# A change to a kernel

A Trainium2 kernel in raw Bass. Each change is traced through the code before it is run; then its result is given, and at the end why.

## The kernel

This version passes the check below. Parts that the changes do not touch are left out, as marked.

~~~python
from contextlib import ExitStack
import numpy as np
import concourse.bass as bass
from concourse import mybir
F32 = mybir.dt.float32
F32R = mybir.dt.float32r
ALU = mybir.AluOpType
ACT = mybir.ActivationFunctionType
AX = mybir.AxisListType
RMAX = bass.bass_isa.ReduceOp.max
P = 128
NB = 8
HID = 512
KT = HID // P
TOK = NB * P
HALF = TOK // 2
G = 4
NE = 8
RANK = 32
LN_EPS = 1e-5
class Attention:
    def __init__(self, name, kv_heads, hd, sources, bias, kv0, q0, o0, halves, tail=None):
        self.name, self.kv_heads, self.hd, self.sources, self.bias = name, kv_heads, hd, sources, bias
        self.kv0, self.q0, self.o0 = kv0, q0, o0
        self.halves = halves
        self.keys = sources * P
        self.scale = float(1.0 / np.sqrt(hd))
        self.score_banks = self.keys * G // 512
        self.q_uses = G * 2
        self.kv_uses = sources * 4
        self.proj = self.q_uses + self.kv_uses
        self.evacs = self.proj // 2
        self.v_groups = sources
        self.tiles = 3 if hd == 96 else G
        self.double = sources == 1
        self.q_steps = [(4, 5), (), (6, 7)] if sources == 2 else [(4,), (5,), (6, 7)]
        early = min(self.kv_uses, 6)
        self.ahead = [("kv", u) for u in range(early)] + [("q", u) for u in range(4)]\
            + [("kv", u) for u in range(early, self.kv_uses)]
        n = len(self.ahead)
        self.ahead_steps = [self.ahead[:n // 2], self.ahead[n // 2:n * 3 // 4], self.ahead[n * 3 // 4:]]
        order = []
        for b in range(NB):
            if b == 2:
                order += [("q", u) for u in self.q_steps[2]]
            order += [("s", b)] * self.score_banks
            if b < 2:
                order += [("q", u) for u in self.q_steps[b]]
        order += self.ahead
        assert len(order) % 4 == 0
        own = order[:-len(self.ahead)]
        if tail:
            at = own.index(("s", 5)) + self.score_banks
            own = own[:at] + tail
        self.orders = {False: order, True: own}
        self.bank = {use: order.index(use) % 4 for use in order}
        self.last_bank = {use: own.index(use) % 4 for use in own}
    def score_bank(self, b, last):
        return (self.last_bank if last else self.bank)["s", b]
    def place(self, kind, u):
        return self.ahead.index((kind, u)) if (kind, u) in self.ahead else len(self.ahead) + u - 4
    def projected(self, it, kind, u):
        return it * self.proj + self.place(kind, u) + 1
    def evacuated(self, it, kind, u):
        return it * self.evacs + self.place(kind, u) // 2 + 1
    def wait_bank(self, pe, S, it, kind, n, q_drained=-1, last=False, drained=None):
# ... lines 67 to 92 left out
        self.o_hi_done = sem(f"{prefix}_o_hi_done")
        self.o_lo_done = sem(f"{prefix}_o_lo_done")
# ... lines 95 to 100 left out
    def __init__(self, sem, prefix, bufs, banks):
        self.bufs = bufs
        self.banks = banks
        self.stat = sem(f"{prefix}_stat")
        self.var = sem(f"{prefix}_var")
        self.rstd = sem(f"{prefix}_rstd")
        self.shift = sem(f"{prefix}_shift")
        self.xn = sem(f"{prefix}_xn")
        self.t = sem(f"{prefix}_t")
        self.hi = sem(f"{prefix}_hi")
        self.lo = sem(f"{prefix}_lo")
# ... lines 112 to 155 left out
def build_program(nc, A, out):
    L0 = Attention("L0", 4, 96, 2, False, kv0=0, q0=0, o0=0, halves=0,
                   tail=[("x", 0), ("x", 1), ("s", 6), ("s", 6), ("s", 7), ("s", 7), ("x", 2), ("x", 3),
                         ("lin", 0), ("lin", 1), ("x", 4), ("x", 5)])
# ... lines 160 to 164 left out
    EXPERT = L0.kv_heads
    UP = EXPERT + 1
    FC2 = L0.kv_heads
    DOWN = FC2 + 1
    F1_A = L1.kv0 + L1.kv_heads
    F1_W = L1.q0 + L1.kv_heads
    with ExitStack() as ctx:
        def sb(name, shape, dt=F32, stack=ctx):
            return stack.enter_context(nc.sbuf_tensor(name, shape, dt))
        def sem(name):
            return ctx.enter_context(nc.semaphore(name))
# ... lines 176 to 185 left out
        o_hi, o_lo = sb("o_hi", [P, 2048], F32R), sb("o_lo", [P, 2048], F32R)
# ... lines 187 to 217 left out
        with ExitStack() as st:
            ZH = RANK + NE
# ... lines 220 to 227 left out
            AC = HALF // P
# ... lines 229 to 234 left out
            HI, LO, AGAIN = slice(0, RANK), slice(RANK, 2 * RANK), slice(2 * RANK, 3 * RANK)
            b3 = sb("b3", [3 * RANK, HID], F32R, st)
            zp3 = sb("zp3", [3 * RANK, TOK], F32R, st)
        work = ctx.enter_context(nc.psum_tensor("work", [P, 4, 512], F32))
        pt = ctx.enter_context(nc.psum_tensor("pt", [P, 2, 512], F32))
        ov = ctx.enter_context(nc.psum_tensor("ov", [P, 512], F32))
        yb = ctx.enter_context(nc.psum_tensor("yb", [P, 512], F32))
        y2 = [yb, ov]
        logitsT = relu[:, :, :].rearrange("p a t -> p (a t)")
        d2 = [ov[:, :], pt[:, 1, :]]
        def o_buf(L, part, b):
            if L.double and b % 2:
                return (pT_hi, pT_lo)[part][:, 1, :].rearrange("p (g q) -> p g q", g=G)
            return (oT_hi, oT_lo)[part][:, :, :]
        ov_heads = ov[:, :].rearrange("p (g q) -> p g q", g=G)
        def o_parts(L):
            if L.tiles == G:
                return [((slice(0, L.hd),), (slice(0, L.hd),))]
            third = L.hd // 3
            return [((slice(0, L.hd), slice(0, 3)), (slice(0, L.hd), slice(0, 3)))]\
                + [((slice(L.hd, P), t), (slice(third * t, third * (t + 1)), 3)) for t in range(3)]
        def y_buf(L, b):
            return pt[:, 1, :] if L.double and b % 2 else yb[:, :]
        def xn_buf(n, b):
            if n.bufs == 2:
                return relu[:, b % 2, :]
            if n is N[0]:
                return prob[:, b // 2 % 2, b % 2 * HID:(b % 2 + 1) * HID]
            return vT[:, b % 4 * HID:(b % 4 + 1) * HID]
        def x_bank(n, b):
            if n is N[0]:
                return (pt[:, 0, :], pt[:, 1, :], ov[:, :], yb[:, :])[b % 4]
            return pt[:, b % 2, :] if n is N[2] else work[:, n.banks[b], :]
# ... lines 268 to 275 left out
        o_loaded, o_hi_done, o_lo_done = sem("o_loaded"), sem("o_hi_done"), sem("o_lo_done")
# ... lines 277 to 281 left out
        S0, S1 = AttentionSems(sem, "L0"), AttentionSems(sem, "L1")
        N = [NormSems(sem, "ln0", 4, ()),
# ... lines 284 to 286 left out
        NA = NormSems(sem, "ln_acc", NB, ())
# ... lines 288 to 292 left out
        def _(sp):
            def load(raw, src, loaded, lo_done, n):
                sp.wait_ge(lo_done, n)
                sp.dma_start(raw, src).then_inc(loaded, 16)
            sp.dma_start(kv_raw[:, 0:768], A["l0_kv"][0]).then_inc(kv_loaded, 16)
            for k in range(KT):
                sp.dma_start(qT[:, k, :], A["ctxT"][:, k, :]).then_inc(c_loaded[k], 16)
            sp.dma_start(x[:, 0:4, :], A["x"][0:4].rearrange("b t d -> t b d")).then_inc(x_loaded[0], 16)
            sp.dma_start(ident[:, :], A["ident"]).then_inc(const_loaded, 16)
            sp.dma_start(gate_raw[:, :, :], A["gate"]).then_inc(const_loaded, 16)
            sp.dma_start(q_raw[:, 0:1536], A["l0_q"][0]).then_inc(q_loaded, 16)
            sp.dma_start(x[:, 4:8, :], A["x"][4:8].rearrange("b t d -> t b d")).then_inc(x_loaded[1], 16)
            sp.dma_start(o_raw[:, 0:1536], A["l0_o"][0]).then_inc(o_loaded, 16)
            sp.dma_start(bo_bc[:, :], A["bo"]).then_inc(bo_loaded, 16)
            with sp.Fori(1, L0.kv_heads) as it:
                load(kv_raw[:, 0:768], A["l0_kv"][it], kv_loaded, kv_lo_done, it)
                load(q_raw[:, 0:1536], A["l0_q"][it], q_loaded, q_lo_done, it)
                load(o_raw[:, 0:1536], A["l0_o"][it], o_loaded, o_lo_done, it)
            load(kv_raw[:, 0:1024], A["fc1"], kv_loaded, kv_lo_done, FC1)
            load(q_raw[:, 0:512], A["expert"], q_loaded, q_lo_done, EXPERT)
            load(o_raw[:, 0:1024], A["fc2"], o_loaded, o_lo_done, FC2)
            sp.wait_ge(S0.y_done, L0.kv_heads * NB)
            sp.wait_ge(S0.o_lo_done, L0.kv_heads * NB)
            sp.dma_start(gamma[:, :], A["gamma"]).then_inc(ffn0_loaded, 16)
            sp.dma_start(beta[:, :], A["beta"]).then_inc(ffn0_loaded, 16)
            load(q_raw[:, :], A["up"][0], q_loaded, q_lo_done, UP)
            load(o_raw[:, :], A["down"][0], o_loaded, o_lo_done, DOWN)
            load(q_raw[:, :], A["up"][1], q_loaded, q_lo_done, UP + 1)
            load(kv_raw[:, 0:1030], A["l1_kv"][0], kv_loaded, kv_lo_done, L1.kv0)
            load(o_raw[:, :], A["down"][1], o_loaded, o_lo_done, DOWN + 1)
            load(q_raw[:, :], A["l1_q"][0], q_loaded, q_lo_done, L1.q0)
            load(o_raw[:, :], A["l1_o"][0], o_loaded, o_lo_done, L1.o0)
            with sp.Fori(1, L1.kv_heads) as it:
                load(kv_raw[:, 0:1030], A["l1_kv"][it], kv_loaded, kv_lo_done, it + L1.kv0)
                load(q_raw[:, :], A["l1_q"][it], q_loaded, q_lo_done, it + L1.q0)
                load(o_raw[:, :], A["l1_o"][it], o_loaded, o_lo_done, it + L1.o0)
            load(kv_raw[:, 0:KT * ZH], A["A"], kv_loaded, kv_lo_done, F1_A)
            load(q_raw[:, :], A["W"], q_loaded, q_lo_done, F1_W)
            sp.wait_ge(S1.scores_done, L1.kv_heads * NB)
            for dst, src in ((limes, "LiMEs"), (pick, "pick"), (b_bc, "b"), (z_bias, "z_bias")):
                sp.dma_start(dst[:, :], A[src]).then_inc(ffn1_loaded, 16)
            for rows in (HI, LO, AGAIN):
                sp.dma_start(b_raw[rows, :], A["Bmat"]).then_inc(ffn1_loaded, 16)
            for b in range(NB):
                sp.wait_ge(f1.done, b + 1)
                sp.dma_start(out[b], x[:, b, :]).then_inc(out_stored, 16)
            sp.wait_ge(out_stored, 16 * NB)
        @block.tensor
        def _(pe):
            def product(dst, pairs, first=True, last=True):
                n = len(pairs)
                for k, ((l_hi, l_lo), (r_hi, r_lo)) in enumerate(pairs):
                    pe.matmul(dst, l_hi, r_hi, start=first and k == 0, stop=False)
                    pe.matmul(dst, l_hi, r_lo, start=False, stop=False)
                    mm = pe.matmul(dst, l_lo, r_hi, start=False, stop=last and k == n - 1)
                return mm
            def weights(hi, lo, width, at, n):
                return [(hi[:, k * width + at:k * width + at + n], lo[:, k * width + at:k * width + at + n])
                        for k in range(KT)]
            def columns(hi, lo, at, n):
                return [(hi[:, k, at:at + n], lo[:, k, at:at + n]) for k in range(KT)]
# ... lines 354 to 373 left out
            def transpose_v(L, S, it, g):
                if g:
                    pe.wait_ge(S.v_lo_done, it * L.v_groups + g)
                else:
                    pe.wait_ge(S.dve_evac, L.evacuated(it, "kv", 3))
                    if L.double:
                        pe.wait_ge(S.max_done, it * NB + 1)
                for j in range(8):
                    mm = pe.transpose(pt[:, j // 4, j % 4 * P:j % 4 * P + L.hd],
                                      vT[0:L.hd, (8 * g + j) * P:(8 * g + j + 1) * P], ident[0:L.hd, 0:L.hd])
                mm.then_inc(S.vt_done, 1)
            def scores(L, S, it, b, norm=None):
                if b == 0:
                    pe.wait_ge(S.act_evac, it * L.evacs + len(L.ahead) // 2)
                    pe.wait_ge(S.dve_evac, it * L.evacs + len(L.ahead) // 2)
                if b == 4:
                    pe.wait_ge(S.act_evac, L.evacuated(it, "q", 6))
                    pe.wait_ge(S.dve_evac, L.evacuated(it, "q", 7))
                L.wait_bank(pe, S, it, "s", b, 7 if b == 4 else -1, norm is not None, norm and {"x": norm.lo})
                bank = L.score_bank(b, norm is not None)
                dst = work[:, bank:bank + L.score_banks, :].rearrange("p a (g k) -> p (a g) k", k=L.keys)
                for g in range(G):
                    mm = pe.matmul(dst[:, g, :], qT[0:L.hd, g, b * P:(b + 1) * P],
                                   kT[0:L.hd, b * L.keys:(b + 1) * L.keys], start=True, stop=True)
                mm.then_inc(S.scores_done, 1)
            def transpose_p(L, S, it, b):
                pe.wait_ge(S.norm_done, it * NB + (b + 1))
                if b == 0:
                    pe.wait_ge(S.v_lo_done, (it + 1) * L.v_groups)
                for c in range(L.sources):
                    for g in range(G):
                        mm = pe.transpose(pt[:, c, g * P:(g + 1) * P],
                                          prob[:, b % 2, g * L.keys + c * P:g * L.keys + (c + 1) * P],
                                          ident[:, :])
                    mm.then_inc(S.pt_done, 1)
            def values(L, S, it, b):
                if b:
                    pe.wait_ge(S.o_lo_done, it * NB + b)
                for c in range(L.sources):
                    pe.wait_ge(S.pt_lo_done, (it * NB + b) * L.sources + (c + 1))
                    at = (c * NB + b) * L.hd
                    mm = product(ov[0:L.hd, :], [((v_hi[:, at:at + L.hd], v_lo[:, at:at + L.hd]),
                                                  (pT_hi[:, c, :], pT_lo[:, c, :]))], c == 0, c == L.sources - 1)
                mm.then_inc(S.pv_done, 1)
            def output(L, S, it, b, tiles=None):
                tiles = tiles or range(L.tiles)
                if tiles[0] == 0:
                    if b == 0:
                        pe.wait_ge(o_lo_done, it + (L.o0 + 1))
                    before = 2 if L.double else 1
                    if b >= before:
                        pe.wait_ge(S.y_added, it * NB + (b + 1 - before))
                    pe.wait_ge(S.o_lo_done, it * NB + (b + 1))
                mm = product(y_buf(L, b), [((o_buf(L, 0, b)[:, g, :], o_buf(L, 1, b)[:, g, :]),
                                            (o_hi[:, g * HID:(g + 1) * HID], o_lo[:, g * HID:(g + 1) * HID]))
                                           for g in tiles], tiles[0] == 0, tiles[-1] == L.tiles - 1)
                if tiles[-1] == L.tiles - 1:
                    mm.then_inc(S.y_done, 1)
            def attention_head(L, S, it, norm=None):
                if L.v_groups == 2:
                    transpose_v(L, S, it, 0)
                for i in range(NB + 3):
                    if i < 2:
                        scores(L, S, it, i)
                        for u in L.q_steps[i]:
                            project(L, S, it, "q", u)
                            if u == 4:
                                transpose_v(L, S, it, L.v_groups - 1)
                    elif i == 2:
                        transpose_p(L, S, it, 0)
                        project(L, S, it, "q", 6)
                        values(L, S, it, 0)
                        project(L, S, it, "q", 7)
                        scores(L, S, it, 2)
                    elif i < NB:
                        if L.double:
                            transpose_p(L, S, it, i - 2)
# ... lines 451 to 495 left out
            def early_x(L, S, norm, b):
                L.wait_bank(pe, S, L.kv_heads - 1, "x", b, last=True, drained={**drained_by, "x": norm.lo})
                transpose_x(norm, b, ())
            drained_by = {"x": N[3].lo, "h": f1.H_added, "z": f1.z_evac}
            def fc1(half, m):
                pe.wait_ge(kv_lo_done, FC1 + 1)
                pe.wait_ge(N[1].lo, 4 if half == 0 else NB)
                pe.wait_ge(S0.exp_done, L0.kv_heads * NB * L0.score_banks)
                product(work[:, 2 * half + m, :], list(zip(weights(kv_hi, kv_lo, 256, m * P, P),
                                                           columns(xT_hi, xT_lo, half * HALF, HALF))))\
                    .then_inc(f0.lin, 1)
            def big_h(b):
                if b == 0:
                    pe.wait_ge(q_lo_done, F1_W + 1)
                pe.wait_ge(N[3].lo, b + 1)
                L1.wait_bank(pe, S1, L1.kv_heads - 1, "h", b, last=True, drained=drained_by)
                product(work[:, L1.last_bank["h", b], :],
                        [((xT_hi[:, k, b * P:(b + 1) * P], xT_lo[:, k, b * P:(b + 1) * P]),
                          (q_hi[:, k * HID:(k + 1) * HID], q_lo[:, k * HID:(k + 1) * HID]))
                         for k in range(KT)]).then_inc(f1.H, 1)
            def attention(L, S, norm):
                with pe.Fori(0, L.kv_heads - 1) as it:
                    attention_head(L, S, it)
                attention_head(L, S, L.kv_heads - 1, norm)
            def transpose_x(n, b, bank_free=None):
                pe.wait_ge(n.xn, b + 1)
                if bank_free:
                    pe.wait_ge(*bank_free)
                elif bank_free is None and b >= 4:
                    pe.wait_ge(n.lo, b - 3)
                for k in range(KT):
                    mm = pe.transpose(x_bank(n, b)[:, k * P:(k + 1) * P], xn_buf(n, b)[:, k * P:(k + 1) * P],
                                      ident[:, :])
                mm.then_inc(n.t, 1)
            def drained(n):
                pe.wait_ge(n.lo, NB)
            def project_context(u, ks, first, last):
                w = weights(kv_hi, kv_lo, 2 * L0.hd, u % 2 * L0.hd, L0.hd)
                c = columns(cT_hi, cT_lo, u // 2 * HALF, HALF)
                return product(work[0:L0.hd, L0.bank["kv", u], :], [(w[k], c[k]) for k in ks], first, last)
# ... lines 536 to 543 left out
            for u in range(4):
                project_context(u, [2, 3], False, True).then_inc(S0.proj_done, 1)
                transpose_x(N[0], u, ())
            def evac_of(L, S, kind, u):
                return (S.act_evac if u % 2 == 0 else S.dve_evac), L.evacuated(0, kind, u)
# ... lines 549 to 562 left out
            attention(L0, S0, N[1])
            def expert(half, tiles=range(2)):
                pe.wait_ge(q_lo_done, EXPERT + 1)
                pe.wait_ge(f0.lin_lo, 4 * half + 2)
                for m in tiles:
                    product(work[:, 2 * half + m, :],
                            [((q_hi[:, k * 256 + m * P:k * 256 + (m + 1) * P],
                               q_lo[:, k * 256 + m * P:k * 256 + (m + 1) * P]),
                              (h_hi[:, k, half * HALF:(half + 1) * HALF], h_lo[:, k, half * HALF:(half + 1) * HALF]))
                             for k in range(2)]).then_inc(f0.lin, 1)
            def gate(half):
                pe.wait_ge(f0.gate_split_lo, 1)
                return product(pt[0:NE, half, :], [((gate_hi[:, k, :], gate_lo[:, k, :]), xt)
                                                   for k, xt in enumerate(columns(xT_hi, xT_lo, half * HALF, HALF))])
# ... lines 577 to 587 left out
            for b in range(NB):
                mm = pe.transpose(pt[:, 0, b * NE:(b + 1) * NE], logitsT[0:NE, b * P:(b + 1) * P], ident[0:NE, 0:NE])
            mm.then_inc(f0.gate, 1)
            pe.wait_ge(o_lo_done, FC2 + 1)
            for b in range(NB):
                pe.wait_ge(f0.lin_lo, 4 if b < 4 else 8)
# ... lines 594 to 599 left out
            def mlp_half(hf, norm=None):
                pe.wait_ge(q_lo_done, hf + (UP + 1))
                for u in range(8):
# ... lines 603 to 605 left out
                    product(work[:, u % 4, :], list(zip(weights(q_hi, q_lo, HID, m * P, P),
                                                        columns(xT_hi, xT_lo, half * HALF, HALF)))).then_inc(f0.up, 1)
                pe.wait_ge(o_lo_done, hf + (DOWN + 1))
                for b in range(NB):
                    pe.wait_ge(f0.h_lo, hf * 8 + (4 if b < 4 else 8))
# ... lines 611 to 632 left out
            def z_half(half):
                if half == 0:
                    pe.wait_ge(kv_lo_done, F1_A + 1)
                pe.wait_ge(N[3].lo, 4 * half + 4)
                L1.wait_bank(pe, S1, L1.kv_heads - 1, "z", half, last=True, drained=drained_by)
                product(work[0:ZH, L1.last_bank["z", half], :],
                        list(zip(weights(kv_hi, kv_lo, ZH, 0, ZH), columns(xT_hi, xT_lo, half * HALF, HALF))))\
                    .then_inc(f1.z, 1)
# ... lines 641 to 648 left out
            pe.wait_ge(f1.z_evac, 2)
            pe.wait_ge(S1.y_added, L1.kv_heads * NB)
            small = pt[:, 0, 0:2 * AC * NE].rearrange("p (a c e) -> p a c e", a=2, c=AC)
            for c in range(AC):
                mm = pe.matmul(small[:, :, c, :], zT[:, 2 * P * c + 1:2 * P * (c + 1):2], pick[:, :],
                               start=True, stop=True)
            mm.then_inc(f1.small, 1)
            for b in range(5, NB):
                big_h(b)
            pe.wait_ge(f1.w, 1)
            for c in range(AC):
                mm = pe.transpose(pt[0:NE, 1, c * P:(c + 1) * P], lg[5][:, c, :], ident[:, :])
            mm.then_inc(f1.wT, 1)
            pe.wait_ge(f1.wT_evac, 1)
            pe.matmul(yb[0:RANK, :], limes[:, :], wT[:, :], start=True, stop=True).then_inc(f1.pmix, 1)
# ... lines 664 to 672 left out
        def _(act):
            def split_hi(hi, raw, start, end, rows, loaded, in_use, at, value):
                act.wait_ge(loaded, at * 16 + 16)
                if in_use is not None:
                    act.wait_ge(in_use, value)
                return act.activation(hi[0:rows, start:end], raw[0:rows, start:end], ACT.Copy)
            def copy_bias(at):
                act.wait_ge(kv_loaded, at * 16 + 16)
                act.activation(bias_now[:, 0:G], kv_raw[:, 1024:1024 + G], ACT.Copy, scale=L1.scale)
                act.activation(bias_now[:, G:G + 2], kv_raw[:, 1024 + G:1030], ACT.Copy).then_inc(bias_copied, 2)
            def evac_projection(L, S, dst, bank, done, col, scale):
                act.wait_ge(S.proj_done, done)
                if L.bias:
                    act.activation(dst, work[0:L.hd, bank, :], ACT.Identity, bias=bias_now[:, col:col + 1],
                                   scale=scale).then_inc(S.act_evac, 1)
                else:
                    act.activation(dst, work[0:L.hd, bank, :], ACT.Copy, scale=scale).then_inc(S.act_evac, 1)
            def evacuate(L, S, it, *uses):
                for kind, u in uses:
                    if u % 2 == 0:
                        if kind == "kv":
                            src, half = u // 4, u // 2 % 2
                            dst = kT[0:L.hd, 0:NB * L.keys].rearrange("p (b s k) -> p b s k", b=NB, k=P)
                            dst = dst[:, 4 * half:4 * half + 4, src, :]
                        else:
                            half, g = u // G, u % G
                            dst = qT[0:L.hd, g, half * HALF:(half + 1) * HALF]
                        evac_projection(L, S, dst, L.bank[kind, u], L.projected(it, kind, u),
                                        G if kind == "kv" else g, 1.0 if kind == "kv" else L.scale)
            def evac_v(L, S, it, g):
                act.wait_ge(S.vt_done, it * L.v_groups + (g + 1))
                act.activation(v_hi[:, 8 * g * L.hd:8 * (g + 1) * L.hd].rearrange("p (j d) -> p j d", d=L.hd),
                               pt[:, :, :].rearrange("p a (j d) -> p (a j) d", d=P)[:, :, 0:L.hd], ACT.Copy)\
                    .then_inc(S.v_hi_done, 1)
            def pT_upper(L, S, it, b):
                for c in range(L.sources):
                    act.wait_ge(S.pt_done, (it * NB + b) * L.sources + (c + 1))
                    act.activation(pT_hi[:, c, :], pt[:, c, :], ACT.Copy).then_inc(S.pt_hi_done, 1)
            def oT_upper(L, S, it, b):
                act.wait_ge(S.pv_done, it * NB + (b + 1))
                for dst, src in o_parts(L):
                    copy = act.activation(o_buf(L, 0, b)[dst], ov_heads[src], ACT.Copy)
                copy.then_inc(S.o_hi_done, 1)
            def lin_hi(w):
                half, which, m = w // 4, w // 2 % 2, w % 2
                act.wait_ge(f0.lin, w + 1)
                act.activation(h_hi[:, 2 * which + m, half * HALF:(half + 1) * HALF], work[:, 2 * half + m, :], ACT.Copy)\
                    .then_inc(f0.lin_hi, 1)
            def head(L, S, it, norm, next_kv, next_q):
                if L.v_groups == 2:
                    evac_v(L, S, it, 0)
                for i in range(NB + 3):
                    if not L.double and i >= 4:
                        oT_upper(L, S, it, i - 3)
                    if norm is not None and not L.double and i == 6:
                        norm_hi(norm, 0)
                        norm_hi(norm, 1)
                    if i >= NB and norm is None:
                        evacuate(L, S, it + 1, *L.ahead_steps[i - NB])
                    b = i - 2
                    if i == (2 if L.double else 1) or 4 <= i < NB + 2:
                        pT_upper(L, S, it, max(b, 0))
                    if (i if L.double else i - 1) in (3, 4, 5):
                        next_weights(L, S, it, i if L.double else i - 1, norm, next_kv, next_q)
                    if i == 2:
                        evacuate(L, S, it, ("q", 6))
                    if i == 2 or L.double and 3 <= i < NB:
                        oT_upper(L, S, it, b)
                    if i == 2:
                        pT_upper(L, S, it, 1)
                    if i < NB:
                        act.wait_ge(S.max_done, it * NB + (i + 1))
                        bank = L.score_bank(i, norm is not None)
                        s = work[:, bank:bank + L.score_banks, :].rearrange("p a (g k) -> p (a g) k", k=L.keys)
                        for g in range(G):
                            e = act.activation(prob[:, i % 2, g * L.keys:(g + 1) * L.keys], s[:, g, :], ACT.Exp,
                                               bias=neg_max[:, i % 2, g:g + 1],
                                               accum_out=exp_sum[:, i % 2, g:g + 1])
                            if (g + 1) % (G // L.score_banks) == 0:
                                e.then_inc(S.exp_done, 1)
                    if i < 2:
                        evacuate(L, S, it, *[("q", u) for u in L.q_steps[i]])
                    if i == 0:
                        evac_v(L, S, it, L.v_groups - 1)
                        split_hi(o_hi, o_raw, 0, L.tiles * HID, P, o_loaded, S.scores_done, it + L.o0, it * NB + 1)\
                            .then_inc(o_hi_done, 1)
                    if norm is not None and 4 <= i < NB:
                        normalise_x(norm, i - 4, x[:, i - 4, :])
                    if norm is not None and L.double:
                        if i >= NB:
                            normalise_x(norm, i - 4, x[:, i - 4, :])
                        if i >= 5:
                            norm_hi(norm, i - 5)
                    elif norm is not None and i == NB:
                        norm_hi(norm, 2)
                        norm_hi(norm, 3)
                    if norm is not None and not L.double and i >= NB:
                        normalise_x(norm, i - 4, x[:, i - 4, :])
                        if i > NB:
                            norm_hi(norm, i - 5)
                            lin_hi(i - NB - 1)
                    if L.double and i in (NB, NB + 1):
                        oT_upper(L, S, it, b)
# ... lines 776 to 788 left out
            def attention(L, S, norm, next_kv, next_q, own_kv, own_q):
                with act.Fori(0, L.kv_heads - 1) as it:
                    head(L, S, it, None, own_kv, own_q)
                head(L, S, L.kv_heads - 1, norm, next_kv, next_q)
            def normalise_x(n, b, src, dst=None):
                act.wait_ge(n.shift, b + 1)
                if dst is None:
                    if b >= n.bufs:
                        act.wait_ge(n.t, b - n.bufs + 1)
                    dst = xn_buf(n, b)
                act.activation(dst, src, ACT.Identity, bias=minus_mean[:, b:b + 1], scale=rstd[:, b:b + 1])\
                    .then_inc(n.xn, 1)
            def norm_hi(n, b):
                act.wait_ge(n.t, b + 1)
                act.activation(xT_hi[:, :, b * P:(b + 1) * P], x_bank(n, b).rearrange("p (k t) -> p k t", k=KT),
                               ACT.Copy).then_inc(n.hi, 1)
            split_hi(kv_hi, kv_raw, 0, 768, P, kv_loaded, None, 0, 0).then_inc(kv_hi_done, 1)
            for k in range(KT):
                act.wait_ge(c_loaded[k], 16)
                act.activation(cT_hi[:, k, :], qT[:, k, :], ACT.Copy).then_inc(c_hi_done, 1)
            act.wait_ge(const_loaded, 32)
            act.activation(gate_hi[:, :, :], gate_raw[:, :, :], ACT.Copy).then_inc(f0.gate_split_hi, 1)
            for b in range(4):
                normalise_x(N[0], b, x[:, b, :])
# ... lines 813 to 828 left out
            lin_hi(3)
            split_hi(o_hi, o_raw, 0, 1024, P, o_loaded, S0.y_done, FC2, L0.kv_heads * NB).then_inc(o_hi_done, 1)
            for w in range(4, 8):
                lin_hi(w)
            split_hi(q_hi, q_raw, 0, 2048, P, q_loaded, f0.lin, UP, 8).then_inc(q_hi_done, 1)
            split_hi(o_hi, o_raw, 0, 2048, P, o_loaded, f0.down, DOWN, NB).then_inc(o_hi_done, 1)
            def square_hi(hf, u):
                half, m = u // 4, u % 4
                act.wait_ge(f0.sq, hf * 8 + (u + 1))
                act.activation(h_hi[:, m, half * HALF:(half + 1) * HALF], h_f[:, u % 2, :], ACT.Copy)\
                    .then_inc(f0.h_hi, 1)
            def mlp_half(hf):
                for u in range(8):
                    act.wait_ge(f0.up, hf * 8 + (u + 1))
                    act.activation(relu[:, u % 2, :], work[:, u % 4, :], ACT.Relu).then_inc(f0.relu, 1)
                    if u:
                        square_hi(hf, u - 1)
                square_hi(hf, 7)
# ... lines 847 to 849 left out
            split_hi(kv_hi, kv_raw, 0, 1024, P, kv_loaded, f0.lin, L1.kv0, 8).then_inc(kv_hi_done, 1)
            split_hi(o_hi, o_raw, 0, 2048, P, o_loaded, f0.down, DOWN + 1, 2 * NB).then_inc(o_hi_done, 1)
            mlp_half(1)
            split_hi(q_hi, q_raw, 0, 2048, P, q_loaded, f0.up, L1.q0, 16).then_inc(q_hi_done, 1)
# ... lines 854 to 876 left out
            act.wait_ge(ffn1_loaded, 7 * 16)
            act.activation(b3[:, :], b_raw[:, :], ACT.Copy).then_inc(f1.b_hi, 1)
            act.wait_ge(f1.dve, 10)
            act.activation(lg[2][:, :, :], lg[1][:, :, :], ACT.Exp).then_inc(f1.exp, 1)
            act.wait_ge(f1.dve, 13 + AC + 1)
            act.activation(lg[4][:, :, :], lg[3][:, :, :], ACT.Exp, scale=-2.0).then_inc(f1.exp, 1)
            for half in range(2):
                act.wait_ge(f1.zp, half + 1)
                at = slice(half * HALF, (half + 1) * HALF)
                act.activation(zp3[HI, at], zp[:, at], ACT.Copy).then_inc(f1.zp_hi, 1)
                act.activation(zp3[AGAIN, at], zp[:, at], ACT.Copy).then_inc(f1.zp_again, 1)
        @block.gpsimd
        def _(pool):
            def split_lo(lo, raw, hi, n, rows, hi_done, done, at):
                pool.wait_ge(hi_done, at + 1)
                pool.tensor_tensor(lo[0:rows, 0:n], raw[0:rows, 0:n], hi[0:rows, 0:n].bitcast(F32), ALU.subtract)\
                    .then_inc(done, 1)
            def split_lo_part(lo, raw, hi, start, end, hi_done, at):
                pool.wait_ge(hi_done, at + 1)
                return pool.tensor_tensor(lo[:, start:end], raw[:, start:end], hi[:, start:end].bitcast(F32),
                                          ALU.subtract)
            def normalise(L, S, it, b):
                pool.wait_ge(S.rcp_done, it * NB + (b + 1))
                p = prob[:, b % 2, 0:G * L.keys].rearrange("p (g k) -> p g k", g=G)
                pool.tensor_tensor(p, p, exp_rcp[:, b % 2, :].unsqueeze(2).broadcast_to([P, G, L.keys]), ALU.mult)\
                    .then_inc(S.norm_done, 1)
            def add_b(b):
                pool.wait_ge(ffn1_loaded, 7 * 16)
                pool.wait_ge(N[3].xn, b + 1)
                pool.tensor_tensor(x[:, b, :], x[:, b, :], b_bc[:, :], ALU.add).then_inc(f1.b_added, 1)
            def head(L, S, it, next_kv, next_q, norm=None):
                for b in range(NB):
                    if norm is not None and b >= 4:
                        rstd_of(norm, b - 4)
                    normalise(L, S, it, b)
                    if b == 0:
                        split_lo(o_lo, o_raw, o_hi, L.tiles * HID, P, o_hi_done, o_lo_done, it + L.o0)
                    if b == 3:
                        split_lo(kv_lo, kv_raw, kv_hi, next_kv, P, kv_hi_done, kv_lo_done, it + (L.kv0 + 1))
                    if b == 4:
                        split_lo_part(q_lo, q_raw, q_hi, 0, next_q // 2, q_half_done, it + L.halves)\
                            .then_inc(q_lo_half, 1)
                    if b == 5:
                        split_lo_part(q_lo, q_raw, q_hi, next_q // 2, next_q, q_hi_done, it + (L.q0 + 1))\
                            .then_inc(q_lo_done, 1)
                if norm is not None:
                    for b in range(4, NB):
                        rstd_of(norm, b)
                        if L.double:
                            add_b(b - 4)
            def attention(L, S, norm, next_kv, next_q, own_kv, own_q):
                with pool.Fori(0, L.kv_heads - 1) as it:
                    head(L, S, it, own_kv, own_q)
                head(L, S, L.kv_heads - 1, next_kv, next_q, norm)
            def rstd_of(n, b):
                at = slice(b, b + 1)
                pool.wait_ge(n.var, b + 1)
                pool.tensor_tensor(rstd[:, at], var_eps[:, at], minus_half[:, :], ALU.pow).then_inc(n.rstd, 1)
# ... lines 935 to 956 left out
            def mlp_half(hf):
                for u in range(8):
                    pool.wait_ge(f0.relu, hf * 8 + (u + 1))
                    if hf or u >= 2:
                        pool.wait_ge(f0.h_lo, hf * 8 + (u - 1))
                    pool.tensor_tensor(h_f[:, u % 2, :], relu[:, u % 2, :], relu[:, u % 2, :], ALU.mult)\
                        .then_inc(f0.sq, 1)
# ... lines 964 to 993 left out
        def _(dve):
            def evac_projection(L, S, dst, bank, done, col, scale):
                dve.wait_ge(S.proj_done, done)
                if L.bias:
                    dve.tensor_scalar(dst, work[0:L.hd, bank, :], scale, bias_now[:, col:col + 1], ALU.mult, ALU.add)\
                        .then_inc(S.dve_evac, 1)
                else:
                    dve.tensor_scalar(dst, work[0:L.hd, bank, :], scale, None, ALU.mult).then_inc(S.dve_evac, 1)
            def evacuate(L, S, it, *uses):
                for kind, u in uses:
                    if u % 2 == 1:
                        half, g = u // G, u % G
                        if kind == "kv":
                            at = u // 4 * TOK + u // 2 % 2 * HALF
                            dst = vT[0:L.hd, at:at + HALF]
                        else:
                            dst = qT[0:L.hd, g, half * HALF:(half + 1) * HALF]
                        evac_projection(L, S, dst, L.bank[kind, u], L.projected(it, kind, u),
                                        G + 1 if kind == "kv" else g, 1.0 if kind == "kv" else L.scale)
            def evac_v(L, S, it, g):
                dve.wait_ge(S.v_hi_done, it * L.v_groups + (g + 1))
                at = slice(8 * g * L.hd, 8 * (g + 1) * L.hd)
                dve.tensor_tensor(v_lo[:, at].rearrange("p (j d) -> p j d", d=L.hd),
                                  pt[:, :, :].rearrange("p a (j d) -> p (a j) d", d=P)[:, :, 0:L.hd],
                                  v_hi[:, at].bitcast(F32).rearrange("p (j d) -> p j d", d=L.hd),
                                  ALU.subtract).then_inc(S.v_lo_done, 1)
            def add_y(L, S, it, b):
                dve.wait_ge(S.y_done, it * NB + (b + 1))
                dve.tensor_tensor(x[:, b, :], x[:, b, :], y_buf(L, b), ALU.add).then_inc(S.y_added, 1)
            def head(L, S, it, norm=None):
                if L.v_groups == 2:
                    evac_v(L, S, it, 0)
                for i in range(NB + 3):
                    b = i - 2
                    if not L.double and i >= 4:
                        oT_lower(L, S, it, i - 3)
                    if norm is not None and not L.double and i == 6:
                        norm_lo(norm, 0)
                        norm_lo(norm, 1)
                    if i >= NB and norm is None:
                        evacuate(L, S, it + 1, *L.ahead_steps[i - NB])
                    if L.double and (i == 2 or 4 <= i < NB + 2):
                        pT_lower(L, S, it, b)
                    if i == 2:
                        oT_lower(L, S, it, 0)
                        evacuate(L, S, it, ("q", 7))
                    if i < NB:
                        negative_max(L, S, it, i, norm is not None)
                    if i == 2:
                        pT_lower(L, S, it, 1)
                    if not L.double and (i == 1 or 4 <= i < NB + 2):
                        pT_lower(L, S, it, max(b, 0))
                    if norm is not None and i >= 4:
                        shift(norm, i - 4)
                    if L.double and 3 <= i < NB + 2:
                        oT_lower(L, S, it, b)
                    if i >= 3:
                        add_share(L, S, it, i - 3, norm)
                    if i < NB:
                        dve.wait_ge(S.exp_done, it * (NB * L.score_banks) + (i + 1) * L.score_banks)
                        dve.reciprocal(exp_rcp[:, i % 2, :], exp_sum[:, i % 2, :]).then_inc(S.rcp_done, 1)
                    if i == 0:
                        evac_v(L, S, it, L.v_groups - 1)
                    if i < 2:
                        evacuate(L, S, it, *[("q", u) for u in L.q_steps[i]])
                    if norm is not None and L.double and i >= 5:
                        norm_lo(norm, i - 5)
                        if i > NB:
                            add_h(i - NB - 1)
                    elif norm is not None and not L.double and i == NB:
                        norm_lo(norm, 2)
                        norm_lo(norm, 3)
                    elif norm is not None and i > NB:
                        norm_lo(norm, i - 5)
                        lin_lo(i - NB - 1)
                if norm is not None:
                    shift(norm, NB - 1)
            def negative_max(L, S, it, b, last):
                dve.wait_ge(S.scores_done, it * NB + (b + 1))
                bank = L.score_bank(b, last)
                s = work[:, bank:bank + L.score_banks, :].rearrange("p a (g k) -> p (a g) k", k=L.keys)
                dve.tensor_reduce(neg_max[:, b % 2, :], s, AX.X, ALU.max, negate=True).then_inc(S.max_done, 1)
            def add_share(L, S, it, b, norm):
                if L.bias and b == 0:
                    dve.wait_ge(bo_added, NB)
                add_y(L, S, it, b)
                if norm is not None:
                    dve.wait_ge(S.y_added, it * NB + (b + 1))
                    statistics(norm, x, b)
            def lin_lo(w):
                half, which, m = w // 4, w // 2 % 2, w % 2
                dve.wait_ge(f0.lin_hi, w + 1)
                at = (slice(None), 2 * which + m, slice(half * HALF, (half + 1) * HALF))
                dve.tensor_tensor(h_lo[at], work[:, 2 * half + m, :], h_hi[at].bitcast(F32), ALU.subtract)\
                    .then_inc(f0.lin_lo, 1)
            def pT_lower(L, S, it, b):
                for c in range(L.sources):
                    dve.wait_ge(S.pt_hi_done, (it * NB + b) * L.sources + (c + 1))
                    dve.tensor_tensor(pT_lo[:, c, :], pt[:, c, :], pT_hi[:, c, :].bitcast(F32), ALU.subtract)\
                        .then_inc(S.pt_lo_done, 1)
            def oT_lower(L, S, it, b):
                dve.wait_ge(S.o_hi_done, it * NB + (b + 1))
                for dst, src in o_parts(L):
                    lower = dve.tensor_tensor(o_buf(L, 1, b)[dst], ov_heads[src],
                                              o_buf(L, 0, b)[dst].bitcast(F32), ALU.subtract)
                lower.then_inc(S.o_lo_done, 1)
            def attention(L, S, norm):
                with dve.Fori(0, L.kv_heads - 1) as it:
                    head(L, S, it)
                head(L, S, L.kv_heads - 1, norm)
            def statistics(n, src, b):
                dve.bn_stats(stats[:, b, :], src[:, b, :]).then_inc(n.stat, 1)
                dve.wait_ge(n.stat, 2 * b + 1)
                dve.bn_aggr(mean_var[:, b, :], stats[:, b, :]).then_inc(n.stat, 1)
                dve.wait_ge(n.stat, 2 * b + 2)
                dve.tensor_scalar(var_eps[:, b:b + 1], mean_var[:, b, 1:2], LN_EPS, None, ALU.add).then_inc(n.var, 1)
            def shift(n, b):
                dve.wait_ge(n.rstd, b + 1)
                dve.scalar_tensor_tensor(out=minus_mean[:, b:b + 1], in0=mean_var[:, b, 0:1], scalar=-1.0,
                                         in1=rstd[:, b:b + 1], op0=ALU.mult, op1=ALU.mult).then_inc(n.shift, 1)
            def add_h(b):
                dve.wait_ge(f1.H, b + 1)
                dve.wait_ge(f1.b_added, b + 1)
                dve.tensor_tensor(x[:, b, :], x[:, b, :], work[:, L1.last_bank["h", b], :], ALU.add)\
                    .then_inc(f1.H_added, 1)
            def norm_lo(n, b):
                dve.wait_ge(n.hi, b + 1)
                dve.tensor_tensor(xT_lo[:, :, b * P:(b + 1) * P], x_bank(n, b).rearrange("p (k t) -> p k t", k=KT),
                                  xT_hi[:, :, b * P:(b + 1) * P].bitcast(F32), ALU.subtract).then_inc(n.lo, 1)
            for k in (0, 1, 3):
                dve.wait_ge(c_hi_done, k + 1)
                dve.tensor_tensor(cT_lo[:, k, :], qT[:, k, :], cT_hi[:, k, :].bitcast(F32), ALU.subtract)\
                    .then_inc(c_lo_done, 1)
            dve.wait_ge(x_loaded[0], 16)
# ... lines 1128 to 1168 left out
            def square_lo(hf, u):
                half, m = u // 4, u % 4
                dve.wait_ge(f0.h_hi, hf * 8 + (u + 1))
                at = (slice(None), m, slice(half * HALF, (half + 1) * HALF))
                dve.tensor_tensor(h_lo[at], h_f[:, u % 2, :], h_hi[at].bitcast(F32), ALU.subtract)\
                    .then_inc(f0.h_lo, 1)
            def add_down(hf, b):
                dve.wait_ge(f0.down, hf * 8 + (NB + b + 1))
                dve.wait_ge(f0.added, hf * 8 + (b + 1))
                dve.tensor_tensor(acc[:, b, :], acc[:, b, :], y2[b % 2][:, :], ALU.add).then_inc(f0.added, 1)
# ... lines 1179 to 1184 left out
            def add_norm(b):
                dve.wait_ge(f0.scaled, b + 1)
                dve.wait_ge(f0.beta_added, b + 1)
                dve.tensor_tensor(x[:, b, :], x[:, b, :], acc[:, b, :], ALU.add).then_inc(f0.x_done, 1)
            def statistics_x(b):
                dve.wait_ge(f0.x_done, b + 1)
                statistics(N[2], x, b)
# ... lines 1192 to 1220 left out
            def evac_z(half):
                dve.wait_ge(f1.z, half + 1)
                dve.wait_ge(ffn1_loaded, 7 * 16)
                dve.tensor_scalar(zT[:, half * HALF:(half + 1) * HALF], work[0:ZH, L1.last_bank["z", half], :],
                                  z_bias[:, :], None, ALU.add).then_inc(f1.z_evac, 1)
# ... lines 1226 to 1237 left out
            def chained(ins):
                ins.then_inc(f1.dve, 1)
                step[0] += 1
                dve.wait_ge(f1.dve, step[0])
            def per_row(r):
                return r[:, :].unsqueeze(2).broadcast_to([P, AC, NE])
# ... lines 1244 to 1292 left out
def laid_out(i):
    def tiles(w):
        return w.reshape(-1, P, w.shape[-1]).transpose(1, 0, 2).reshape(P, -1)
    def rows(v):
        return np.broadcast_to(v, (P, v.shape[0]))
# ... lines 1298 to 1334 left out
def kernel(**inputs):
    import concourse.bacc as bacc
    from concourse.bass_utils import run_bass_kernel_spmd
    nc = bacc.Bacc("TRN2", target_bir_lowering=False, num_devices=1)
    arrays = laid_out({n: np.asarray(v) for n, v in inputs.items()})
    aps = {n: nc.dram_tensor(f"in_{n}", v.shape, mybir.dt.from_np(v.dtype), kind="ExternalInput").ap()
           for n, v in arrays.items()}
    out = nc.dram_tensor("out_0", (NB, P, HID), F32, kind="ExternalOutput").ap()
    build_program(nc, aps, out)
    result = run_bass_kernel_spmd(nc, [{f"in_{n}": v for n, v in arrays.items()}], core_ids=[0])
    return result.results[0]["out_0"]
~~~

## The check

Each version is built for the chip and then run in the instruction-level simulator with its race detector on. The run must end, and the outputs must be finite and agree with the reference within bounds. A version can fail by a data race, a semaphore race, a deadlock, NaN or inf, wrong values, a read of memory that it has not written, or a refusal by the build. The simulator fills memory that was never written with NaN and refuses most reads of bytes that still belong to an earlier tile.

## Change 1, to the kernel above

~~~diff
--- before.py
+++ after.py
@@ -33,6 +33,7 @@
         self.v_groups = sources
         self.tiles = 3 if hd == 96 else G
         self.double = sources == 1
+        self.o_count = 1 if self.tiles == G else 4
         self.q_steps = [(4, 5), (), (6, 7)] if sources == 2 else [(4,), (5,), (6, 7)]
         early = min(self.kv_uses, 6)
         self.ahead = [("kv", u) for u in range(early)] + [("q", u) for u in range(4)]\
@@ -312,7 +313,7 @@
             load(q_raw[:, 0:512], A["expert"], q_loaded, q_lo_done, EXPERT)
             load(o_raw[:, 0:1024], A["fc2"], o_loaded, o_lo_done, FC2)
             sp.wait_ge(S0.y_done, L0.kv_heads * NB)
-            sp.wait_ge(S0.o_lo_done, L0.kv_heads * NB)
+            sp.wait_ge(S0.o_lo_done, L0.kv_heads * NB * L0.o_count)
             sp.dma_start(gamma[:, :], A["gamma"]).then_inc(ffn0_loaded, 16)
             sp.dma_start(beta[:, :], A["beta"]).then_inc(ffn0_loaded, 16)
             load(q_raw[:, :], A["up"][0], q_loaded, q_lo_done, UP)
@@ -408,7 +409,7 @@
                     mm.then_inc(S.pt_done, 1)
             def values(L, S, it, b):
                 if b:
-                    pe.wait_ge(S.o_lo_done, it * NB + b)
+                    pe.wait_ge(S.o_lo_done, (it * NB + b) * L.o_count)
                 for c in range(L.sources):
                     pe.wait_ge(S.pt_lo_done, (it * NB + b) * L.sources + (c + 1))
                     at = (c * NB + b) * L.hd
@@ -423,10 +424,11 @@
                     before = 2 if L.double else 1
                     if b >= before:
                         pe.wait_ge(S.y_added, it * NB + (b + 1 - before))
-                    pe.wait_ge(S.o_lo_done, it * NB + (b + 1))
-                mm = product(y_buf(L, b), [((o_buf(L, 0, b)[:, g, :], o_buf(L, 1, b)[:, g, :]),
-                                            (o_hi[:, g * HID:(g + 1) * HID], o_lo[:, g * HID:(g + 1) * HID]))
-                                           for g in tiles], tiles[0] == 0, tiles[-1] == L.tiles - 1)
+                for g in tiles:
+                    pe.wait_ge(S.o_lo_done, (it * NB + b) * L.o_count + (min(g + 1, L.o_count - 1) + 1))
+                    mm = product(y_buf(L, b), [((o_buf(L, 0, b)[:, g, :], o_buf(L, 1, b)[:, g, :]),
+                                                (o_hi[:, g * HID:(g + 1) * HID], o_lo[:, g * HID:(g + 1) * HID]))],
+                                 g == 0, g == L.tiles - 1)
                 if tiles[-1] == L.tiles - 1:
                     mm.then_inc(S.y_done, 1)
             def attention_head(L, S, it, norm=None):
@@ -711,8 +713,7 @@
             def oT_upper(L, S, it, b):
                 act.wait_ge(S.pv_done, it * NB + (b + 1))
                 for dst, src in o_parts(L):
-                    copy = act.activation(o_buf(L, 0, b)[dst], ov_heads[src], ACT.Copy)
-                copy.then_inc(S.o_hi_done, 1)
+                    act.activation(o_buf(L, 0, b)[dst], ov_heads[src], ACT.Copy).then_inc(S.o_hi_done, 1)
             def lin_hi(w):
                 half, which, m = w // 4, w // 2 % 2, w % 2
                 act.wait_ge(f0.lin, w + 1)
@@ -1092,11 +1093,10 @@
                     dve.tensor_tensor(pT_lo[:, c, :], pt[:, c, :], pT_hi[:, c, :].bitcast(F32), ALU.subtract)\
                         .then_inc(S.pt_lo_done, 1)
             def oT_lower(L, S, it, b):
-                dve.wait_ge(S.o_hi_done, it * NB + (b + 1))
-                for dst, src in o_parts(L):
-                    lower = dve.tensor_tensor(o_buf(L, 1, b)[dst], ov_heads[src],
-                                              o_buf(L, 0, b)[dst].bitcast(F32), ALU.subtract)
-                lower.then_inc(S.o_lo_done, 1)
+                for part, (dst, src) in enumerate(o_parts(L)):
+                    dve.wait_ge(S.o_hi_done, (it * NB + b) * L.o_count + (part + 1))
+                    dve.tensor_tensor(o_buf(L, 1, b)[dst], ov_heads[src], o_buf(L, 0, b)[dst].bitcast(F32),
+                                      ALU.subtract).then_inc(S.o_lo_done, 1)
             def attention(L, S, norm):
                 with dve.Fori(0, L.kv_heads - 1) as it:
                     head(L, S, it)
~~~

### Trace

1. The diff, hunk by hunk.
- Hunk 1 adds `self.o_count`: 4 when `tiles != G`, else 1. L0 has `hd` 96, so `tiles` is 3 and `o_count` is 4. L1's definition is left out; its load `o_raw[:, :]` of 2048 columns fits `tiles == G`, so `o_count` is 1.
- Hunk 2 scales the SP wait on `S0.o_lo_done` by `L0.o_count`.
- Hunk 3 scales the wait on `S.o_lo_done` in `values`, which writes PSUM `ov`.
- Hunk 4 splits the product in `output` into one product per tile `g`, each with its own wait on `S.o_lo_done`. It touches `y_buf`, `o_buf`, `o_hi` and `o_lo`.
- Hunk 5 makes each ScalarE copy in `oT_upper` increment `S.o_hi_done`. The copies read `ov_heads` and write `oT_hi`.
- Hunk 6 makes each VectorE subtract in `oT_lower` wait for its own part and increment `S.o_lo_done`. The subtracts read `ov_heads` and `oT_hi`, and write `oT_lo`.

2. The parts for L0. `third` is 32, and `o_parts` gives four (dst, src) pairs:
- part 0: dst partitions 0:96, heads 0:3; src `ov_heads[0:96, 0:3]`, columns 0:384.
- part 1: dst `[96:128, 0]`; src `ov_heads[0:32, 3]`, columns 384:512.
- part 2: dst `[96:128, 1]`; src `ov_heads[32:64, 3]`.
- part 3: dst `[96:128, 2]`; src `ov_heads[64:96, 3]`.

`ov` is `[P, 512]` fp32, which is 2 KiB per partition, one bank. All four sources lie in that bank. Part 0 covers quadrants 0, 1 and 2. Parts 1, 2 and 3 cover quadrants 0, 1 and 2 respectively.

3. Counts. Each block now adds 4 to `S0.o_hi_done` and 4 to `S0.o_lo_done`.
- `oT_lower` with it=0, b=0 waits for 1, 2, 3, 4. With it=1, b=3 it waits for 45 to 48. With it=3, b=7 it waits for 125 to 128.
- The total is 4·8·4 = 128, which equals the SP wait `L0.kv_heads * NB * L0.o_count`.
- For L1 every expression reduces to `it * NB + b + 1`, since `min(g + 1, 0) + 1` is 1. L1's counts are as before.

Other waits on these semaphores may stand in the left-out lines of `wait_bank`, `attention_head` or `next_weights`; they are not assessed. The printed counts are all reachable, so no printed wait on these two semaphores asks for more than their increments add up to.

4. Does `output` read `oT` parts too early? Tile `g` reads `oT_hi[:, g, :]` and `oT_lo[:, g, :]` on all 128 partitions. That needs part 0 (rows 0:96) and part g+1 (rows 96:128).
- g=0 waits for base+2, g=1 for base+3, g=2 for base+min(3,3)+1 = base+4.
- Base+2 is the count of parts 0 and 1 on the single VectorE producer. Each of those parts waited for its own `o_hi_done` value, so the `hi` halves are written as well.
- For it=3, b=7 the waits are 126, 127 and 128.

The thresholds match the parts that each tile reads.

5. Accumulation flags. Before the change, `start` was set on the first pair when `tiles[0] == 0`, and `stop` on the last pair when `tiles[-1] == L.tiles - 1`. Now they are `g == 0` and `g == L.tiles - 1`. For contiguous tile ranges these mark the same matmuls. `mm.then_inc(S.y_done, 1)` still sits on the last matmul. The waits on `o_lo_done` (weights) and `S.y_added` stay ahead of the loop, so `y_buf` is handled as before.

6. Does `values` overwrite `ov` while it is still read? `pe.wait_ge(S.o_lo_done, (it * NB + b) * L.o_count)` gives 4 for it=0, b=1 and 124 for it=3, b=7. That is every VectorE part of block b−1, and part 3 waited for `o_hi_done` at the full count, so the ScalarE reads are done too. For b=0 with it>0, the previous head's `output` of block 7 waited for the full count at g=2 before its last tile; its place in the PE order is in left-out lines. This wait closes the write-after-read for b>0.

7. Is `oT_hi` overwritten while VectorE still reads it? `oT_upper` waits `S.pv_done` at `it * NB + (b + 1)`. That `values` call waited for all four lower parts of block b−1 (step 6). The relation to the PE reads in `output` runs through the same `pv_done` wait as before the change. No new exposure appears here.

8. Do ScalarE and VectorE meet in the `ov` bank? Before the change, `dve.wait_ge(S.o_hi_done, it * NB + (b + 1))` was met only by the increment on the last copy, so the VectorE subtracts started after the ScalarE copies of the block. Now, at it=0, b=0:
- ScalarE issues four copies after `act.wait_ge(S.pv_done, 1)`, with no wait between them.
- Copy 0 completes and `o_hi_done` becomes 1.
- VectorE part 0 passes `dve.wait_ge(S.o_hi_done, 1)` and reads `ov` partitions 0:96, columns 0:384.
- ScalarE copies 1, 2 and 3 read `ov` partitions 0:32, 32:64 and 64:96, columns 384:512, right behind copy 0.

Nothing makes ScalarE wait for `o_lo_done`, and nothing makes VectorE part 0 wait beyond count 1. The two engines are therefore unordered on one bank, in quadrants 0, 1 and 2.

9. Does read against read on disjoint columns count? The Trainium skill, "PSUM — Partial Sum Buffer", states that two different engines on one bank and quadrant at once raise `PSUM_COLLISION`. It includes a ScalarE read against a VectorE read, and disjoint columns of the bank, and says that colliding readers mostly get wrong data. Only different quadrants or different banks run clean. VectorE part 0 shares a quadrant with each of ScalarE copies 1 to 3, so the conflict is real.

10. The remaining pairs. VectorE part 1 (quadrant 0) can overlap ScalarE copies 2 and 3 (quadrants 1 and 2). VectorE part 2 (quadrant 1) can overlap copy 3 (quadrant 2). These lie in different quadrants and are clean by the quadrant rule. On the SBUF side, VectorE part 0 reads `oT_hi[0:96, 0:3]` while ScalarE writes `oT_hi[96:128, t]`, which are disjoint bytes. All operands are the ones of the passing kernel: one PSUM input per `tensor_tensor`, SBUF outputs. No space is added.

11. Semaphore ambiguity. Each of the two semaphores keeps a single incrementing engine, and each increment is attached to its own engine instruction. The waits at intermediate counts name a definite part in that engine's stream. No mix of producers can fill a count.

12. Weighing. Counts, flags and the PE waits hold. The fault found is the missing order between VectorE part 0 and ScalarE copies 1 to 3 on the `ov` bank. The order is missing on every schedule and first arises at L0, it=0, b=0, in the `i == 2` step. Wrong values would only follow from that collision. The main doubt is whether the race detector treats two reads of disjoint columns as a bank conflict; the check lists PSUM bank conflicts among data races. The forecast is a data race on PSUM bank `ov`.

Verdict before the run: it fails with a data race (chance of passing: 20 in 100).

### Result

The version failed with a data race.

~~~text
PsumBankConflict: PSUM bank conflict (core 0): DVE READ(ov) and the earlier Activation READ(ov) both use PSUM bank 6, partitions 0-31, and nothing orders them: the earlier instruction is Activation instruction #46 and engine DVE is only synchronized with Activation instructions through #45.
Prior Instruction I-3394 : ACT Activation out=[dt.float32r@oT_hi_set+49152:[[512, 32], [1, 128]]] in=[dt.float32@ov_set+384:[[512, 32], [1, 128]], 0, 1, 0] func=ActivationFunctionType.Copy  update:S[L0_o_hi_done]++1
Current Instruction I-4757 : DVE TensorTensor wait:S[L0_o_hi_done]>=R[DVE_tmp_4754] out=[dt.float32r@oT_lo_set:[[512, 96], [1, 384]]] in=[dt.float32@ov_set:[[512, 96], [1, 384]], dt.float32@oT_hi_set:[[512, 96], [1, 384]]] op=AluOpType.subtract  update:S[L0_o_lo_done]++1
~~~

## Trying a fix

Steps 8 and 9 found it: Activation #46 is copy 1 (`ov_set+384`, partitions 0-31); DVE's part 0 knows only #45, copy 0, in bank 6. A repair must order every copy before the first subtract; part 0 spans all three quadrants, so reordering parts cannot.

~~~diff
--- before.py
+++ after.py
@@ -1094,6 +1094,6 @@
                         .then_inc(S.pt_lo_done, 1)
             def oT_lower(L, S, it, b):
-                for part, (dst, src) in enumerate(o_parts(L)):
-                    dve.wait_ge(S.o_hi_done, (it * NB + b) * L.o_count + (part + 1))
+                dve.wait_ge(S.o_hi_done, (it * NB + (b + 1)) * L.o_count)
+                for dst, src in o_parts(L):
                     dve.tensor_tensor(o_buf(L, 1, b)[dst], ov_heads[src], o_buf(L, 0, b)[dst].bitcast(F32),
                                       ALU.subtract).then_inc(S.o_lo_done, 1)
~~~

For L0 the wait is 4 at block 0 and 128 at the last, each reached by its block's four copies, so no subtract meets a copy in `ov`. The subtracts still signal singly, and `output` keeps its per-tile waits. For L1 the count is unchanged. The remaining risk is a left-out wait on either semaphore that still uses the old count, or a fault hidden behind this one; a pass is likely. Chance of passing: 85 in 100.

The patched version passed the check.

The run confirms that waiting for all four copies clears the conflict with the per-tile waits of `output` kept; the patched version was not run on a chip. It cures the fault. It gives up every overlap of copies and subtracts within a block, so no printed wait uses the single copy increments any more. "reordering parts cannot" is false: subtracts ordered 1, 2, 3, 0 with waits 2, 3, 4, 4 above the base order every same-quadrant pair. So "must order every copy before the first subtract" is false too. With part 0 last, every tile's wait in `output` would have to be the full count.

## Why change 1 failed

The deciding rule comes from the message and from the Trainium skill, "PSUM — Partial Sum Buffer": two engines may not access one bank and quadrant at once, reads against reads and disjoint columns included. On a chip, overlapping reads would mostly return wrong data. The original kernel had the same reads, protected by `copy.then_inc(S.o_hi_done, 1)` on the last copy alone.

The trace in hindsight. Step 8 decided it, and step 9 supplied the rule. Two sentences of the trace are false, and neither changes the verdict. Step 12 says that the check lists PSUM bank conflicts among data races; the printed check names data races but no bank conflicts, and it is the result that classes this one as a data race. Step 3 says that for L1 every expression reduces to `it * NB + b + 1`; the wait in `values` reduces to `it * NB + b`, which is also its old count. The result settles the doubt of step 12: two reads of disjoint columns count as a bank conflict. Step 10's different-quadrant overlaps are gone from the patched version, so its run does not test them. The finer PE waits of step 4 remain, and the passing run bears them out together with the rest. Step 1 inferred L1's `o_count` from a load width and step 3 used it, and step 6 left the b=0 order to left-out lines; neither bears on the fault. The buffers `oT_hi` and `oT_lo` that step 1 names are those of L0; for a layer with `double` set, `o_buf` returns `pT_hi` and `pT_lo` in odd blocks.

To carry over. When a semaphore between two engines that access the same PSUM bank is split into per-part increments, list the bank and the 32-partition quadrants of each part, and check that each access released early is ordered, before or after, against every access of the other engine to the same bank and quadrant, reads against reads and disjoint columns included.
